# A change to a kernel

A Trainium2 kernel in raw Bass. Each change is traced through the code before it is run; then its result is given, and at the end why.

## The inputs

The reference program's inputs, by name, type and shape:

~~~text
x: float32 [4, 32, 128, 128]
L0_conv_filters: float32 [24, 2, 15, 15]
L0_conv_w1: float32 [32, 768]
L0_conv_b1: float32 [32]
L1_conv_weight: float32 [32, 32, 5, 5]
L2_conv_w1: float32 [32, 128]
L2_conv_b1: float32 [128]
L2_conv_w2: float32 [128, 288]
L2_conv_b2: float32 [288]
L3_conv_weights1: float32 [32, 32, 16, 16]
~~~

## The kernel

This version passes the check below. Parts that the changes do not touch are left out, as marked.

~~~python
import math
from contextlib import ExitStack
import numpy as np
import concourse.bass as bass
from concourse import mybir
from concourse.alu_op_type import AluOpType as ALU
F32 = mybir.dt.float32
F16 = mybir.dt.float16
ACT = mybir.ActivationFunctionType
AX = mybir.AxisListType
ABSMAX = bass.bass_isa.ReduceOp.absmax
B, C, H, W = 4, 32, 128, 128
P = 128
HR, WR = H // 2, W // 2
NPIX = HR * WR
SO = 24
KF = 15
M0 = 4 * SO
TINY = 1e-30
EPS = 1e-5
PADW = WR + 8
ROW = 2 * PADW
PROWS = HR + 7
IMG_RUN = HR * ROW
PLANE = PROWS * ROW + 8
QR = 16
QRUN = QR * ROW
NQ = HR // QR
# ... lines 29 to 34 stand in the diff
K2 = 6
TAPS = 9
TILES = {1: [(i, 7) for i in range(0, 63, 7)] + [(63, 2)],
# ... lines 38 to 56 stand in the diff
TT = NPIX // P
IBAS = 4
INVERSE = [(b, n) for n0, n1 in ((0, IBAS), (IBAS, NCH)) for b in range(B) for n in range(n0, n1)]
def build(nc, xt, xn, fw, w1, lw, v1, v2, w3, w3n, const, basis, ibasis, out):
    es = ExitStack()
    with es:
        def sb(name, shape, dt=F32, stack=es):
            return stack.enter_context(nc.sbuf_tensor(name, shape, dt))
        def sem(name):
            return es.enter_context(nc.semaphore(name))
        X = sb("X", [P, B * NPIX])
# ... lines 68 to 78 left out
        std = sb("std", [P, B])
        rstd = sb("rstd", [P, B])
        shift = sb("shift", [P, B])
# ... lines 82 to 93 stand in the diff
        HL = sb("HL", [P, HR, 2, PADW], F16)
        mv3 = sb("mv3", [P, B, 2])
        zero16 = sb("zero16", [P, P], F16)
# ... lines 97 to 110 stand in the diff
        s0.close()
        s1 = ExitStack()
        t32 = sb("t32", [P, NPIX], F32, s1)
        PH = sb("PH", [P, 2, 2, PR1, PC1], F16, s1)
# ... lines 115 to 143 left out
        xhl = sb("xhl", [P, 2, 2, B * P], F16, s4)
        xT = sb("xT", [P, 2, 2 * B * P], F16, s4)
        s4.close()
        prod = sb("prod", [P, B, C, 2 * C], F32, s3)
        prod0 = sb("prod0", [P, C, 2 * C], F32, s3)
# ... lines 149 to 155 stand in the diff
                for v in [hl_flat[:, 0:4 * CHUNK]]
                + [wload[:, i * 4 * CHUNK:(i + 1) * 4 * CHUNK] for i in range(IBAS - 1)]]
        bas = hl_flat[:, 4 * CHUNK:8 * CHUNK].bitcast(F16).rearrange("p (s h n) -> p s h n", s=4, h=2)
        pc = es.enter_context(nc.psum_tensor("pc", [P, 4, CHUNK], F32))
        py = es.enter_context(nc.psum_tensor("py", [P, 2, CHUNK], F32))
        pn = es.enter_context(nc.psum_tensor("pn", [P, CHUNK], F32))
# ... lines 162 to 168 stand in the diff
        def cc(name):
            at, n = CONST_AT[name]
            return cst[:, at:at + n]
        const_in = sem("const_in")
        xt0_in = [sem(f"xt0_in{h}") for h in range(2)]
        xt_in = sem("xt_in")
        fw_in = sem("fw_in")
        w1_in = sem("w1_in")
        lw_in = sem("lw_in")
        zeros_set = sem("zeros_set")
        zeros_out = sem("zeros_out")
        first_planes = [sem(f"first_planes{i}") for i in range(2)]
        planes_out = sem("planes_out")
# ... lines 182 to 187 stand in the diff
        wall_ready = sem("wall_ready")
        wrec_ready = sem("wrec_ready")
        w1_hi = sem("w1_hi")
        w1_split = sem("w1_split")
# ... lines 192 to 198 stand in the diff
        mag_done = sem("mag_done")
        maghl_done = sem("maghl_done")
        w1x_ready = sem("w1x_ready")
        mixed = sem("mixed")
        group_stat = sem("group_stat")
        x_stat = sem("x_stat")
        mag_hi = sem("mag_hi")
# ... lines 206 to 258 left out
        JOBS = [(1, b) for b in range(B)] + [(2, b) for b in range(B)]
        TILES_BEFORE = [sum(len(TILES[layer]) for layer, _ in JOBS[:k]) for k in range(2 * B + 1)]
        def reflect(engine, rows, link):
# ... lines 262 to 269 left out
            return engine.tensor_copy(rows[:, :, :, WR + 2], rows[:, :, :, 2])
        block = es.enter_context(nc.Block())
        @block.sync
        def _(sp):
            sp.dma_start(fws[:, :, :].rearrange("p g m -> p (g m)"), fw).then_inc(fw_in, 16)
            for h in range(2):
                part = slice(h * NPIX // 2, (h + 1) * NPIX // 2)
# ... lines 277 to 329 stand in the diff
            sp.wait_ge(y_out, NG + 1)
            sp.dma_start(v1s[:, :], v1).then_inc(v_in, 16)
            sp.dma_start(v2s[:, :, :].rearrange("p t m -> p (t m)"), v2).then_inc(v_in, 16)
# ... lines 333 to 338 left out
            for kt in range(2):
                sp.dma_start(WL[:, kt, 0, :], w3[kt]).then_inc(w3_in, 16)
                sp.dma_start(WL[:, kt, 1, :], w3n[kt]).then_inc(w3_in, 16)
# ... lines 342 to 347 left out
            for i, (b, n) in enumerate(INVERSE):
# ... lines 349 to 353 left out
                sp.dma_start(out[:, cols], X[:, cols]).then_inc(saved, 16)
            sp.wait_ge(saved, 16 * len(INVERSE))
        @block.gpsimd
        def _(gp):
            steps = [0]
            def link(ins):
                steps[0] += 1
                ins.then_inc(p_chain, 1)
                gp.wait_ge(p_chain, steps[0])
            nc.gpsimd.memset(zero16[:, :], 0.0).then_inc(zeros_set, 1)
            gp.wait_ge(fmax_ready, 1)
            nc.gpsimd.partition_all_reduce(fall[:, :], fmax[:, :], P, ABSMAX).then_inc(fall_ready, 1)
            for i in range(2):
# ... lines 367 to 372 stand in the diff
                hi = HL[:, :, 0, 4:4 + WR]
                lo = HL[:, :, 1, 4:4 + WR]
                link(nc.gpsimd.tensor_scalar(xb, xb, rstd[:, b:b + 1], shift[:, b:b + 1], ALU.mult, ALU.add))
                if b == 1:
                    for half in range(2):
                        gp.wait_ge(first_planes[half], 64)
                else:
                    gp.wait_ge(planes_out, 64 * (b - 1))
                link(nc.gpsimd.tensor_copy(hi, xb3))
                link(nc.gpsimd.tensor_tensor(lo, xb3, hi, ALU.subtract))
                for a in range(2):
                    for e in range(2):
# ... lines 385 to 393 stand in the diff
            link(nc.gpsimd.tensor_scalar(wl, wl, wrec[:, 1:2], None, ALU.mult))
            link(nc.gpsimd.tensor_copy(flat_h, wl))
            nc.gpsimd.tensor_tensor(lwl[:, :, :].rearrange("p s m -> p (s m)"), wl, flat_h,
                                    ALU.subtract).then_inc(lw_split, 1)
            gp.wait_ge(norm_ready, 3)
            for b in range(2):
                xb = X[:, b * NPIX:(b + 1) * NPIX]
                gp.wait_ge(xn_in[b], 16)
                link(nc.gpsimd.tensor_scalar(xb, xb, rstd[:, b:b + 1], shift[:, b:b + 1], ALU.mult, ALU.add))
                nc.gpsimd.tensor_tensor(xb, xb, xin[b], ALU.add).then_inc(x1_done, 1)
            def low_part(k):
                layer, b = JOBS[k]
                s = k % 2
                if k > 0:
                    gp.wait_ge(hi_done, 2 * (k + 1))
                    nc.gpsimd.tensor_tensor(PH[:, s, 1, 1:1 + HR, 1:1 + WR],
                                            t32[:, :].rearrange("p (r w) -> p r w", w=WR),
                                            PH[:, s, 0, 1:1 + HR, 1:1 + WR], ALU.subtract).then_inc(lo_done, 1)
                rows = PH[:, s, :, :, :]
                if k == 0 or k >= B + 2:
                    return
                if layer == 2:
# ... lines 416 to 418 left out
                    nc.gpsimd.memset(rows[:, :, :, 1 + WR:PC1], 0.0).then_inc(bordered, 1)
                    return
                gp.wait_ge(lo_done, k + 1)
                reflect(nc.gpsimd, rows, link).then_inc(bordered, 1)
            for k in range(2 * B):
                low_part(k)
            gp.wait_ge(w3_in, 64)
# ... lines 426 to 430 left out
            gp.wait_ge(w3max_ready, 1)
            nc.gpsimd.partition_all_reduce(w3all[:, :], w3max[:, :], P, ABSMAX).then_inc(w3all_ready, 1)
            gp.wait_ge(w3rec_ready, 1)
            flat = WW[:, :, :, :, :].rearrange("p k o t i -> p (k o t i)")
            nc.gpsimd.tensor_scalar(flat, flat, w3rec[:, 0:1], 0.5, ALU.mult, ALU.mult).then_inc(ww_ready, 1)
            gp.wait_ge(ww_ready, 1)
            gp.wait_ge(XX_ready, 1)
            for b in range(B):
                nc.gpsimd.tensor_tensor(
                    prod[:, b, :, :], WW[:, 1, :, :, :].rearrange("p o t i -> p o (t i)"),
                    XX[:, 1, b, :, :].rearrange("p t i -> p (t i)").unsqueeze(1).broadcast_to([P, C, 2 * C]),
                    ALU.mult).then_inc(prod_ready, 1)
        @block.scalar
        def _(act):
            def root(j, n):
                act.wait_ge(var_ready, j + 1)
# ... lines 447 to 454 stand in the diff
            act.wait_ge(wrec_ready, 1)
# ... lines 456 to 474 stand in the diff
                                     py[:, :, :].rearrange("p h n -> p (h n)"), ACT.Identity,
                                     bias=cc("b1"), scale=yscale[:, 0:1]).then_inc(y_out, 1)
# ... lines 477 to 534 left out
        def _(ve):
            steps = [0]
            def link(ins):
                steps[0] += 1
                ins.then_inc(v_chain, 1)
                ve.wait_ge(v_chain, steps[0])
# ... lines 541 to 551 left out
            def moments_of(mv, n):
                nc.vector.tensor_copy(mom[:, 0:n, 0], mv[:, 0:n, 0])
                link(nc.vector.tensor_tensor(mom[:, 0:n, 1], mv[:, 0:n, 0], mv[:, 0:n, 0], ALU.mult))
                nc.vector.tensor_tensor(mom[:, 0:n, 1], mom[:, 0:n, 1], mv[:, 0:n, 1], ALU.add).then_inc(moments, 1)
            def finish_norm(j, n, done=None, first=0):
# ... lines 557 to 561 left out
                nc.vector.tensor_scalar(var[:, 0:n], var[:, 0:n], 0.0, EPS, ALU.max, ALU.add).then_inc(var_ready, 1)
# ... lines 563 to 567 left out
                else:
                    ins.then_inc(done, 1)
            nc.vector.memset(zpad[:, :], 0.0).then_inc(zeros_set, 1)
            link(nc.vector.memset(HL[:, :, :, :].rearrange("p r h w -> p (r h w)").bitcast(F32), 0.0))
            ve.wait_ge(fw_in, 16)
            nc.vector.tensor_reduce(fmax[:, :], fws[:, :, :].rearrange("p g (x s) -> p s (g x)", s=SO),
                                    AX.X, ALU.max, apply_absolute_value=True).then_inc(fmax_ready, 1)
            batch_stats(0, xt0_in)
            aggregate(mv, 1)
            moments_of(mv, 1)
# ... lines 578 to 585 stand in the diff
                nc.vector.tensor_tensor(HL[:, rows, 1, 4:4 + WR],
                                        norm0[:, part].rearrange("p (r w) -> p r w", w=WR),
                                        HL[:, rows, 0, 4:4 + WR], ALU.subtract).then_inc(staged, 1)
# ... lines 589 to 622 stand in the diff
            for hi, lo, src in moves:
# ... lines 624 to 630 stand in the diff
            for i, v in enumerate(by_kind(w1max[:, :, :])):
                last = nc.vector.tensor_scalar(v, v, fcol[:, i:i + 1], None, ALU.mult)
            link(last)
            nc.vector.tensor_reduce(wmax[:, 0:1], w1max[:, :, :].rearrange("p q u -> p (q u)"), AX.X,
                                    ALU.max).then_inc(wmax_ready, 1)
            ve.wait_ge(wall_ready, 1)
            link(nc.vector.tensor_scalar(yscale[:, :], wall[:, 0:1], TINY, None, ALU.max))
# ... lines 638 to 676 stand in the diff
                    nc.vector.bn_stats(bst[:, bass.ds(g * 2 + i, 1), :].rearrange("p o s -> p (o s)"),
                                       X[:, bass.ds(g * (2 * CHUNK) + i * CHUNK, CHUNK)]).then_inc(group_stat, 1)
            ve.wait_ge(wrec_ready, 1)
            for i, (hi, lo, w) in enumerate(zip(by_kind(w1hl[:, :, 0, :]), by_kind(w1hl[:, :, 1, :]), by_kind(w1s))):
                ve.wait_ge(w1_hi, i + 1)
                last = nc.vector.scalar_tensor_tensor(lo, w, w1col[:, i:i + 1], hi, ALU.mult, ALU.subtract)
            last.then_inc(w1_split, 1)
            powers(0, 0, 0)
            powers(0, 0, 1)
            split(0, 0, 0)
            powers(0, 0, 2)
# ... lines 688 to 693 stand in the diff
                        if run == 1:
                            for b in range(1, B):
                                nc.vector.bn_stats(
                                    bstx[:, bass.ds(cq + (b - 1) * NCH, 1), :].rearrange("p o s -> p (o s)"),
                                    X[:, bass.ds(cq * CHUNK + b * NPIX, CHUNK)]).then_inc(x_stat, 1)
                    group_stats(g)
                if run == 0:
                    ve.wait_ge(xt_in, 16 * (B - 1) * NCH)
                elif run == 1:
# ... lines 703 to 705 left out
                    ve.wait_ge(lw_in, 16)
# ... lines 707 to 719 left out
                elif run == XSUM + 2:
# ... lines 721 to 723 left out
                    moments_of(mv, 1)
                elif run == XSUM + 3:
# ... lines 726 to 734 stand in the diff
                    powers(g, CQ - 1, s + 3)
            ve.wait_ge(y_out, NG + 1)
            ve.wait_ge(norm_ready, job(0) + 1)
            nc.vector.tensor_scalar(t32[:, :], X[:, 0:NPIX], rstd[:, 0:1], shift[:, 0:1],
                                    ALU.mult, ALU.add).then_inc(hi_done, 1)
            ve.wait_ge(hi_done, 2)
            nc.vector.tensor_tensor(PH[:, 0, 1, 1:1 + HR, 1:1 + WR], t32[:, :].rearrange("p (r w) -> p r w", w=WR),
                                    PH[:, 0, 0, 1:1 + HR, 1:1 + WR], ALU.subtract).then_inc(lo_done, 1)
# ... lines 743 to 748 left out
            def x1(b):
# ... lines 750 to 752 left out
                nc.vector.tensor_tensor(xb, xb, xin[b % 2], ALU.add).then_inc(x1_done, 1)
# ... lines 754 to 762 left out
            def normalise(k):
                ve.wait_ge(hi_done, 2 * k)
                finish_norm(job(k), 1, norm_ready)
                if JOBS[k][0] == 2:
                    ve.wait_ge(norm_ready, job(k) + 1)
                    nc.vector.tensor_scalar(pool[:, 0:1], pn[:, 2:3], rstd[:, 0:1], shift[:, 0:1],
                                            ALU.mult, ALU.add).then_inc(pool_ready, 1)
            def hidden(b):
# ... lines 771 to 773 left out
                nc.vector.tensor_scalar(hid[:, :], pw[:, 8:9], cc("vb1"), 0.0, ALU.add, ALU.max).then_inc(hid_ready, 1)
# ... lines 775 to 795 left out
            def evict(k, i0, i1):
# ... lines 797 to 799 left out
                for i in range(i0, i1):
# ... lines 801 to 805 left out
                    acc = bank(i)[:, 0:n * cols].rearrange("p (r w) -> p r w", w=cols)
                    todo = []
                    for at, size, a, e in parts:
                        lo, hi = max(w0 - a, 0), min(w0 + n - a, HR)
# ... lines 810 to 817 left out
            def x3_stats(k, i):
                at = JOBS[k][1] * NPIX + i * CHUNK
                ve.wait_ge(tile_out, FREE + TILES_BEFORE[k] + i + 2)
                return nc.vector.bn_stats(bst[:, i, :], X[:, at:at + CHUNK])
            for k in range(2 * B):
                tiles = len(TILES[JOBS[k][0]])
# ... lines 824 to 880 left out
            for sgn in range(2):
                tab = sinw if sgn else cosw
                for g in range(4):
                    for kt in range(2):
                        gk = G[:, kt, :].rearrange("p (b c) -> p b c", b=B)
                        acc = pc[:, 2 * sgn + kt, :].rearrange("p (b g c) -> p b g c", b=B, g=4)
# ... lines 887 to 925 left out
            def add(i):
# ... lines 927 to 929 left out
                nc.vector.scalar_tensor_tensor(xc, pc[:, i % 4, :], oscale[:, 0:1], xc,
                                               ALU.mult, ALU.add).then_inc(inv_out, 1)
# ... lines 932 to 939 left out
        def _(pe):
            nc.tensor.sem_inc(conv_done, AHEAD)
            nc.tensor.sem_inc(tile_out, FREE)
            nc.tensor.sem_inc(mixed, 1)
# ... lines 944 to 951 left out
                                           start=True, stop=True)
                ins.then_inc(group_sums, 1)
# ... lines 954 to 1023 stand in the diff
                    for s in range(BODY):
                        step(g, 0, s, first=True)
                    with pe.Fori(1, CQ - 1) as cq:
                        for s in range(BODY):
                            step(g, cq, s)
                    for s in range(BODY):
# ... lines 1030 to 1045 left out
            def window_sum(k, to, row, rows, done=True):
                layer, b = JOBS[k]
                nx, cols = (3, WR + 1) if layer == 1 else (3, WR)
                total, mm = 3 * (K1 if layer == 1 else K2), 0
                for s in range(total // 3):
                    sy, sx = s // nx, s % nx
                    if layer == 1:
                        hi, lo = lwh[:, s, :], lwl[:, s, :]
                    else:
                        hi, lo = W2h[:, b % 2, s, :], W2l[:, b % 2, s, :]
# ... lines 1056 to 1060 left out
            def tiles(k, first, n):
# ... lines 1062 to 1067 left out
                rows, cols = (7, WR + 1) if layer == 1 else (8, WR)
                at = first % 4
                freed = FREE + at + 1 + ((TILES_BEFORE[k - 1] + 4 if k else -6) if first < 4 else TILES_BEFORE[k])
                with pe.Fori(0, n) as i:
                    pe.wait_ge(tile_out, i + freed)
# ... lines 1073 to 1081 left out
            def hidden_sum(b):
# ... lines 1083 to 1085 left out
                nc.tensor.matmul(pw[:, 8:9], v1s[:, :], pool[0:C, 0:1], start=True, stop=True).then_inc(hid_sum, 1)
# ... lines 1087 to 1148 left out
            for i, (b, n) in enumerate(INVERSE):
# ... lines 1150 to 1153 left out
                mm = 0
# ... lines 1155 to 1160 left out
def _const_columns():
    widths = [("group", P), ("channel", P), ("ident", P), ("mirror", 4 * P), ("taps", TAPS * 4 * K2), ("chan", C),
              ("cosw", 8), ("sinw", 8), ("cos", 8), ("sin", 8), ("one", 1), ("b1", 1), ("vb1", 1), ("vb2", TAPS)]
    at, where = 0, {}
# ... lines 1165 to 1168 left out
CONST_AT, CONST_COLS = _const_columns()
# ... lines 1170 to 1199 left out
def _bases():
# ... lines 1201 to 1207 left out
    basis = parts.reshape(2, 4 * P, TT, P).transpose(2, 3, 0, 1).reshape(TT, P, 2 * 4 * P)
    ibasis = parts.reshape(2, 4, P, NCH, CHUNK).transpose(3, 2, 0, 1, 4).reshape(NCH, P, 2 * 4 * CHUNK)
    return np.ascontiguousarray(basis), np.ascontiguousarray(ibasis)
def _phases(v):
    v = v.reshape(B, C, HR, 2, WR, 2).transpose(3, 5, 1, 0, 2, 4)
    return np.ascontiguousarray(v).reshape(P, B * NPIX)
# ... lines 1214 to 1220 stand in the diff
                for e in range(2):
                    dx, dy = i - a, 8 * kt + j - e
                    if 0 <= dx < KF and 0 <= dy < KF:
                        out[p, kt, :, a, e, :] = f[:, :, dy, dx].T
    return out.reshape(P, 4 * M0)
def _mix(w):
# ... lines 1227 to 1242 stand in the diff
    for a in range(2):
        for e in range(2):
            for sy in range(3):
# ... lines 1246 to 1256 left out
def kernel(x, L0_conv_filters, L0_conv_w1, L0_conv_b1, L1_conv_weight, L2_conv_w1, L2_conv_b1, L2_conv_w2,
# ... lines 1258 to 1266 left out
    for name, (at, n) in CONST_AT.items():
# ... lines 1268 to 1270 left out
    arrays = {
# ... lines 1272 to 1277 left out
        "v2": np.ascontiguousarray(np.tile(np.asarray(L2_conv_w2).reshape(P, C, TAPS).transpose(0, 2, 1),
# ... lines 1279 to 1294 left out
~~~

## The check

Each version is built for the chip and then run in the instruction-level simulator with its race detector on. The run must end, and the outputs must be finite and agree with the reference within bounds. A version can fail by a data race, a semaphore race, a deadlock, NaN or inf, wrong values, a read of memory that it has not written, or a refusal by the build. The simulator fills memory that was never written with NaN and refuses most reads of bytes that still belong to an earlier tile.

## Change 1, to the kernel above

~~~diff
--- before.py
+++ after.py
@@ -29,6 +29,7 @@
 NG = B * NQ
 SLOTS = 4
 CQ = C // SLOTS
+HROWS = QR // 2
 CHUNK = 512
 NCH = NPIX // CHUNK
 K1 = 9
@@ -38,19 +39,13 @@
          2: [(i, 8) for i in range(0, 64, 8)] + [(64, 1)]}
 PR1, PC1 = HR + 3, WR + 4
 MODES = 16
-NPAIR = C // 2
-STEPS = 3 * NPAIR
-BODY = 3 * SLOTS // 2
-OUTPUTS = [[[(0, 64)], [(64, 32)]],
-           [[(0, 48), (72, 16)], [(88, 8), (48, 24)]]]
-REACH = [[[0, 1, 2], [2, 3]],
-         [[0, 1, 3], [2, 3]]]
-UNITS = 16
-ROUNDS = [(1, [(0, 0), (0, 1), (0, 2), (1, 2)]),
-          (4, [(2, 0), (2, 1), (2, 2), (3, 2)]),
-          (5, [(1, 0), (1, 1), (4, 0), (4, 1)]),
-          (5, [(3, 0), (3, 1), (5, 0), (5, 1)])]
-MAGS = 5
+PARTS = 3
+BODY = 2 * PARTS
+STEPS = CQ * BODY
+UNITS = 8
+MAGS = 6
+COPIES = 4
+FIRST = (0, 21, HR)
 HALVES = 2
 AHEAD = HALVES * BODY
 FREE = 10
@@ -82,12 +77,11 @@
         fmax = sb("fmax", [P, SO])
         fall = sb("fall", [P, SO])
         frec = sb("frec", [P, SO])
-        frow = sb("frow", [1, 4 * SO])
-        frows = sb("frows", [1, 4, P])
-        fcol = sb("fcol", [P, 4])
+        frows = sb("frows", [1, 2, P])
+        fcol = sb("fcol", [P, 2])
         wmax = sb("wmax", [P, 2])
         w1max = sb("w1max", [P, CQ, UNITS])
-        w1col = sb("w1col", [P, 4])
+        w1col = sb("w1col", [P, 2])
         wall = sb("wall", [P, 2])
         wrec = sb("wrec", [P, 2])
         wload = sb("wload", [P, (IBAS - 1) * 4 * CHUNK])
@@ -97,14 +91,13 @@
         s0 = ExitStack()
         norm0 = sb("norm0", [P, NPIX], F32, s0)
         s0.close()
-        sq = sb("sq", [P, 2, 2, CHUNK], F32, s0)
+        sq = sb("sq", [P, 2, CHUNK], F32, s0)
         power = sb("power", [P, 2, CHUNK], F32, s0)
         mag = sb("mag", [P, 2, CHUNK], F32, s0)
-        powc = sb("powc", [P, 2, CHUNK], F32, s0)
-        mhl = sb("mhl", [P, 2, 6, CHUNK], F16, s0)
-        patch = sb("patch", [P, SLOTS, QR, 2, PADW], F16, s0)
+        mhl = sb("mhl", [P, 2, MAGS, CHUNK], F16, s0)
+        patch = sb("patch", [P, 2, SLOTS, HROWS, 2, PADW], F16, s0)
         fws = sb("fws", [P, 4, M0], F32, s0)
-        fwx = sb("fwx", [P, 2, 2, 384], F16, s0)
+        fwx = sb("fwx", [P, 2, 2, 2, M0], F16, s0)
         w1hl = sb("w1hl", [P, CQ, 2, UNITS * C], F16, s0)
         w1x = sb("w1x", [P, 2, UNITS, C], F16, s0)
         zpad = sb("zpad", [P, PLANE - IMG_RUN - 3 * ROW + 8], F16, s0)
@@ -149,7 +142,7 @@
         s3.close()
         def by_kind(v):
             n = v.shape[2] // UNITS
-            return [v[:, :, u0 * n:u1 * n] for u0, u1 in ((0, 6), (6, 12), (12, 14), (14, 16))]
+            return [v[:, :, u0 * n:u1 * n] for u0, u1 in ((0, 4), (4, 8))]
         hl_flat = HL[:, :, :, :].rearrange("p r h w -> p (r h w)").bitcast(F32)
         xin = [hl_flat[:, 0:NPIX], wload[:, 0:NPIX]]
         ibas = [v.bitcast(F16).rearrange("p (h m n) -> p h m n", h=2, m=4)
@@ -162,7 +155,7 @@
         pw = es.enter_context(nc.psum_tensor("pw", [P, CHUNK], F32))
         w1s = wload[:, 0:CQ * UNITS * C].rearrange("p (q n) -> p q n", q=CQ)
         py16 = py[:, :, :].bitcast(F16)
-        planes = nc.dram_tensor("planes", [P, 4, PLANE], F16)
+        planes = nc.dram_tensor("planes", [P, 4, COPIES, PLANE], F16)
         planes_ap = planes.ap()
         def bank(i):
             return pc[:, i % 4, :] if i < 8 else py[:, i - 8, :]
@@ -182,6 +175,7 @@
         fmax_ready = sem("fmax_ready")
         fall_ready = sem("fall_ready")
         frow_ready = sem("frow_ready")
+        zeros0_out = sem("zeros0_out")
         fcol_ready = sem("fcol_ready")
         fw_split = sem("fw_split")
         wmax_ready = sem("wmax_ready")
@@ -192,7 +186,7 @@
         lw_split = sem("lw_split")
         first_hi = sem("first_hi")
         staged = sem("staged")
-        patch_in = [sem(f"patch_in{i}") for i in range(SLOTS)]
+        patch_in = [sem(f"patch_in{i}") for i in range(2 * SLOTS)]
         conv_done = sem("conv_done")
         square_done = sem("square_done")
         power_done = sem("power_done")
@@ -277,53 +271,67 @@
                 sp.dma_start(X[:, part], xt[:, part]).then_inc(xt0_in[h], 16)
             sp.dma_start(cst[:, :], const).then_inc(const_in, 16)
             sp.dma_start(wload[:, 0:CQ * UNITS * C], w1).then_inc(w1_in, 16)
-            sp.wait_ge(zeros_set, 2)
-            for pr in range(2):
-                for pcol in range(2):
-                    plane = 2 * pr + pcol
-                    top = (4 - pr) * ROW - pcol
-                    end = top + IMG_RUN
-                    sp.dma_start(planes_ap[:, plane, 0:top], zpad[:, 0:top]).then_inc(zeros_out, 16)
-                    sp.dma_start(planes_ap[:, plane, end:PLANE], zpad[:, 0:PLANE - end]).then_inc(zeros_out, 16)
-            for half in range(2):
-                sp.wait_ge(staged, half + 1)
-                rows = slice(half * HR // 2, (half + 1) * HR // 2)
+            def zero_borders(c0, c1, done):
+                for plane in range(4):
+                    top = (4 - plane // 2) * ROW - plane % 2
+                    end = top + IMG_RUN - (COPIES - 1)
+                    for first, n in ((0, top), (end, PLANE - end)):
+                        sp.dma_start(planes_ap[c0:c1, plane, :, first:first + n],
+                                     zpad[c0:c1, 0:n].unsqueeze(1).broadcast_to([c1 - c0, COPIES, n])
+                                     ).then_inc(done, 16)
+            def copies_of(b, plane, at, n):
+                return bass.AP(planes, (b * C * 4 + plane) * COPIES * PLANE + at,
+                               [[4 * COPIES * PLANE, C], [PLANE - 1, COPIES], [1, n]])
+            def stage_first(part):
+                sp.wait_ge(staged, part + 1)
+                r0, r1 = FIRST[part:part + 2]
                 for a in range(2):
                     for e in range(2):
                         plane = 2 * (1 - a) + (1 - e)
-                        at = (3 + a) * ROW - (1 - e) + half * IMG_RUN // 2
                         g = 2 * a + e
-                        sp.dma_start(planes_ap[0:C, plane, at:at + IMG_RUN // 2],
-                                     HL[32 * g:32 * g + 32, rows, :, :].rearrange("p r h w -> p (r h w)")
-                                     ).then_inc(first_planes[half], 16)
-            sp.wait_ge(zeros_out, 16 * 8)
-            for b, q0, q1 in [(0, 0, 1), (0, 1, NQ)] + [(b, 0, NQ) for b in range(1, B)]:
+                        src = HL[32 * g:32 * g + 32, r0:r1, :, :].rearrange("p r h w -> p (r h w)")
+                        sp.dma_start(copies_of(0, plane, (3 + a) * ROW - (1 - e) + r0 * ROW, (r1 - r0) * ROW),
+                                     src.unsqueeze(1).broadcast_to([C, COPIES, (r1 - r0) * ROW])
+                                     ).then_inc(first_planes[part], 16)
+            def patches(b, q, cq):
+                for half in range(2):
+                    sp.wait_ge(conv_done, q * (2 * STEPS) + cq * (2 * BODY) + (2 * (b * NQ * STEPS + PARTS * (half + 1))))
+                    for s in range(SLOTS):
+                        src = bass.AP(planes, cq * (SLOTS * 4 * COPIES * PLANE) + q * QRUN
+                                      + ((b * C + s) * 4 * COPIES * PLANE + half * HROWS * ROW),
+                                      [[PLANE, 4 * COPIES], [ROW, 8], [1, HROWS * ROW]])
+                        sp.dma_start(patch[:, half, s, :, :, :].rearrange("p r h w -> p (r h w)"), src
+                                     ).then_inc(patch_in[half * SLOTS + s], 16)
+            def later_inputs(cq):
+                for later in range(1, B):
+                    sp.dma_start(X[:, bass.ds(cq * CHUNK + later * NPIX, CHUNK)],
+                                 xt[:, bass.ds(cq * CHUNK + later * NPIX, CHUNK)]).then_inc(xt_in, 16)
+            sp.wait_ge(zeros_set, 2)
+            zero_borders(0, C, zeros0_out)
+            sp.wait_ge(zeros0_out, 16 * 8)
+            stage_first(0)
+            sp.wait_ge(first_planes[0], 64)
+            patches(0, 0, 0)
+            stage_first(1)
+            zero_borders(C, P, zeros_out)
+            with sp.Fori(1, CQ) as cq:
+                patches(0, 0, cq)
+                later_inputs(cq)
+            later_inputs(0)
+            sp.wait_ge(w1_split, 1)
+            sp.dma_start(wload[:, 0:K1 * P], lw).then_inc(lw_in, 16)
+            for b, q0 in [(0, 1)] + [(b, 0) for b in range(1, B)]:
                 if b == 0:
-                    sp.wait_ge(first_planes[q0], 64)
+                    sp.wait_ge(first_planes[1], 64)
                 else:
                     sp.wait_ge(planes_out, b * 64)
                 if b == B - 1:
                     sp.dma_start(xin[0], xn[:, 0:NPIX]).then_inc(xn_in[0], 16)
                     sp.wait_ge(lw_split, 1)
                     sp.dma_start(xin[1], xn[:, NPIX:2 * NPIX]).then_inc(xn_in[1], 16)
-                with sp.Fori(q0, q1) as q:
+                with sp.Fori(q0, NQ) as q:
                     with sp.Fori(0, CQ) as cq:
-                        for s in range(SLOTS):
-                            sp.wait_ge(conv_done, q * (HALVES * STEPS) + cq * (HALVES * BODY)
-                                       + (HALVES * (b * NQ * STEPS + 3 * (s // 2 - 1)) + AHEAD))
-                            for plane in range(4):
-                                src = bass.AP(planes, cq * (SLOTS * 4 * PLANE) + q * QRUN
-                                              + ((b * C + s) * 4 * PLANE + plane * PLANE),
-                                              [[ROW, 8], [1, 4], [1, QRUN]])
-                                dst = patch[32 * plane:32 * plane + 32, s, :, :, :].rearrange("p r h w -> p (r h w)")
-                                sp.dma_start(dst, src).then_inc(patch_in[s], 16)
-                        if (b, q0) == (0, 0):
-                            for later in range(1, B):
-                                sp.dma_start(X[:, bass.ds(cq * CHUNK + later * NPIX, CHUNK)],
-                                             xt[:, bass.ds(cq * CHUNK + later * NPIX, CHUNK)]).then_inc(xt_in, 16)
-                if (b, q0) == (0, 0):
-                    sp.wait_ge(w1_split, 1)
-                    sp.dma_start(wload[:, 0:K1 * P], lw).then_inc(lw_in, 16)
+                        patches(b, q, cq)
             for b in range(2, B):
                 sp.wait_ge(x1_done, b - 1)
                 sp.dma_start(xin[b % 2], xn[:, b * NPIX:(b + 1) * NPIX]).then_inc(xn_in[b % 2], 16)
@@ -367,6 +375,7 @@
                 gp.wait_ge(wmax_ready, i + 1)
                 nc.gpsimd.partition_all_reduce(wall[:, i:i + 1], wmax[:, i:i + 1], P, ABSMAX).then_inc(wall_ready, 1)
             gp.wait_ge(norm_ready, 2)
+            gp.wait_ge(zeros_out, 16 * 8)
             for b in range(1, B):
                 xb = X[:, b * NPIX:(b + 1) * NPIX]
                 xb3 = xb.rearrange("p (r w) -> p r w", w=WR)
@@ -385,9 +394,10 @@
                         plane = 2 * (1 - a) + (1 - e)
                         at = (3 + a) * ROW - (1 - e)
                         g = 2 * a + e
-                        gp.dma_start(planes_ap[b * C:(b + 1) * C, plane, at:at + IMG_RUN],
-                                     HL[32 * g:32 * g + 32, :, :, :].rearrange("p r h w -> p (r h w)")
-                                     ).then_inc(planes_out, 16)
+                        to = bass.AP(planes, (b * C * 4 + plane) * COPIES * PLANE + at,
+                                     [[4 * COPIES * PLANE, C], [PLANE - 1, COPIES], [1, IMG_RUN]])
+                        gp.dma_start(to, HL[32 * g:32 * g + 32, :, :, :].rearrange("p r h w -> p (r h w)")
+                                     .unsqueeze(1).broadcast_to([C, COPIES, IMG_RUN])).then_inc(planes_out, 16)
             gp.wait_ge(lw_scale, 1)
             wl = wload[:, 0:K1 * P]
             flat_h = lwh[:, :, :].rearrange("p s m -> p (s m)")
@@ -447,8 +457,8 @@
                 nc.scalar.activation(std[:, 0:n], var[:, 0:n], ACT.Sqrt).then_inc(std_ready, 1)
             root(0, 1)
             act.wait_ge(norm_ready, 1)
-            for half in range(2):
-                rows = slice(half * HR // 2, (half + 1) * HR // 2)
+            for part in range(2):
+                rows = slice(*FIRST[part:part + 2])
                 nc.scalar.activation(HL[:, rows, 0, 4:4 + WR],
                                      X[:, 0:NPIX].rearrange("p (r w) -> p r w", w=WR)[:, rows, :], ACT.Identity,
                                      bias=shift[:, 0:1], scale=rstd[:, 0:1]).then_inc(first_hi, 1)
@@ -456,19 +466,14 @@
             for i, (to, w) in enumerate(zip(by_kind(w1hl[:, :, 0, :]), by_kind(w1s))):
                 nc.scalar.activation(to, w, ACT.Identity, scale=w1col[:, i:i + 1]).then_inc(w1_hi, 1)
             def square(t, k):
-                for i in range(HALVES):
-                    act.wait_ge(conv_done, t * HALVES + (i + 1 + AHEAD))
-                    acc = pc[:, 2 * (k % 2) + i, :]
-                    nc.scalar.activation(sq[:, k % 2, i, :], acc, ACT.Square)
-                    nc.scalar.activation(acc, acc, ACT.Square).then_inc(square_done, 1)
+                act.wait_ge(conv_done, t * 2 + (1 + AHEAD))
+                nc.scalar.activation(sq[:, k % 2, :], pc[:, 2 * (k % 2), :], ACT.Square)
+                act.wait_ge(conv_done, t * 2 + (2 + AHEAD))
+                imag = pc[:, 2 * (k % 2) + 1, :]
+                nc.scalar.activation(imag, imag, ACT.Square).then_inc(square_done, 1)
             def root_of(t, k):
-                if k % BODY == 2:
-                    return
-                act.wait_ge(power_done, t * HALVES + HALVES)
-                if k % BODY == 5:
-                    nc.scalar.activation(powc[:, :, :], powc[:, :, :], ACT.Sqrt).then_inc(mag_done, 1)
-                else:
-                    nc.scalar.activation(mag[:, k % 2, :], power[:, k % 2, :], ACT.Sqrt).then_inc(mag_done, 1)
+                act.wait_ge(power_done, t + 1)
+                nc.scalar.activation(mag[:, k % 2, :], power[:, k % 2, :], ACT.Sqrt).then_inc(mag_done, 1)
             def group_out(g):
                 act.wait_ge(mixed, g * CQ + (CQ + 1))
                 nc.scalar.activation(X[:, bass.ds(g * (2 * CHUNK), 2 * CHUNK)],
@@ -578,8 +583,8 @@
             finish_norm(0, 1, norm_ready)
             ve.wait_ge(norm_ready, 1)
             for half in range(2):
-                rows = slice(half * HR // 2, (half + 1) * HR // 2)
-                part = slice(half * NPIX // 2, (half + 1) * NPIX // 2)
+                rows = slice(*FIRST[half:half + 2])
+                part = slice(FIRST[half] * WR, FIRST[half + 1] * WR)
                 link(nc.vector.tensor_scalar(norm0[:, part], X[:, part], rstd[:, 0:1], shift[:, 0:1],
                                              ALU.mult, ALU.add))
                 ve.wait_ge(first_hi, half + 1)
@@ -589,34 +594,23 @@
             ve.wait_ge(fall_ready, 1)
             link(nc.vector.tensor_scalar(fall[:, :], fall[:, :], TINY, None, ALU.max))
             link(nc.vector.reciprocal(frec[:, :], fall[:, :]))
-            for i in range(4):
-                last = nc.vector.tensor_copy(frow[0:1, i * SO:(i + 1) * SO], fall[0:1, :])
-            link(last)
-            for half in range(2):
-                for c4 in range(2):
-                    n = 32 if c4 else 64
-                    to = frows[0:1, 2 * c4 + half, :].rearrange("o (c m) -> o c m", m=n)
-                    at = 0
-                    for first, run in OUTPUTS[half][c4]:
-                        last = nc.vector.tensor_copy(
-                            to[:, :, at:at + run],
-                            frow[0:1, first:first + run].unsqueeze(1).broadcast_to([1, P // n, run]))
-                        at += run
+            nc.vector.tensor_copy(frows[0:1, 0, :].rearrange("o (c m) -> o c m", m=16),
+                                  fall[0:1, 0:16].unsqueeze(1).broadcast_to([1, 8, 16]))
+            last = nc.vector.tensor_copy(frows[0:1, 1, :].rearrange("o (c m) -> o c m", m=8),
+                                         fall[0:1, 16:SO].unsqueeze(1).broadcast_to([1, 16, 8]))
             last.then_inc(frow_ready, 1)
             link(nc.vector.tensor_tensor(
                 fws[:, :, :].rearrange("p g (x s) -> p (g x) s", s=SO),
                 fws[:, :, :].rearrange("p g (x s) -> p (g x) s", s=SO),
                 frec[:, :].unsqueeze(1).broadcast_to([P, 16, SO]), ALU.mult))
-            fw4 = fws[:, :, :].rearrange("p (k r) m -> p k r m", k=2)
+            fw4 = fws[:, :, :].rearrange("p (k r) (x s) -> p k r x s", k=2, s=SO)
             moves = []
-            for at, (half, c4) in ((0, (0, 0)), (128, (1, 0)), (256, (0, 1)), (320, (1, 1))):
-                n, off = 32 if c4 else 64, 0
-                for first, run in OUTPUTS[half][c4]:
-                    for kt in range(2):
-                        hi, lo = [fwx[:, part, kt, at:at + 2 * n].rearrange("p (r m) -> p r m", r=2)
-                                  [:, :, off:off + run] for part in range(2)]
-                        moves.append((hi, lo, fw4[:, kt, :, first:first + run]))
-                    off += run
+            for kt in range(2):
+                for ri in range(2):
+                    for at, first, n in ((0, 0, 16), (64, 16, 8)):
+                        hi, lo = [fwx[:, part, kt, ri, at:at + 4 * n].rearrange("p (x s) -> p x s", x=4)
+                                  for part in range(2)]
+                        moves.append((hi, lo, fw4[:, kt, ri, :, first:first + n]))
             for hi, lo, src in moves:
                 last = nc.vector.tensor_copy(hi, src)
             link(last)
@@ -624,7 +618,7 @@
                 last = nc.vector.tensor_tensor(lo, src, hi, ALU.subtract)
             last.then_inc(fw_split, 1)
             ve.wait_ge(fcol_ready, 1)
-            link(nc.vector.tensor_copy(fcol[:, :], pw[:, 0:4]))
+            link(nc.vector.tensor_copy(fcol[:, :], pw[:, 0:2]))
             ve.wait_ge(w1_in, 16)
             link(nc.vector.tensor_reduce(w1max[:, :, :], w1s.rearrange("p q (u m) -> p q u m", m=C), AX.X, ALU.max,
                                          apply_absolute_value=True))
@@ -638,39 +632,22 @@
             link(nc.vector.reciprocal(wrec[:, 0:1], yscale[:, :]))
             nc.vector.tensor_scalar(w1col[:, :], fcol[:, :], wrec[:, 0:1], None, ALU.mult).then_inc(wrec_ready, 1)
             def powers(g, cq, k):
-                for i in range(HALVES):
-                    ve.wait_ge(square_done, g * (HALVES * STEPS) + cq * (HALVES * BODY) + (HALVES * k + i + 1))
-                    acc = pc[:, 2 * (k % 2) + i, :]
-                    squares = sq[:, k % 2, i, :]
-                    if k % 3 < 2:
-                        last = nc.vector.tensor_tensor(power[64 * i:64 * i + 64, k % 2, :], acc[0:64, :],
-                                                       squares[64:128, :], ALU.add)
-                    else:
-                        for j in range(2):
-                            ch = 2 * (k // 3 % 2) + j
-                            last = nc.vector.tensor_tensor(powc[32 * ch:32 * ch + 32, i, :], acc[64 * j:64 * j + 32, :],
-                                                           squares[64 * j + 32:64 * j + 64, :], ALU.add)
-                    last.then_inc(power_done, 1)
+                ve.wait_ge(square_done, g * STEPS + cq * BODY + (k + 1))
+                nc.vector.tensor_tensor(power[:, k % 2, :], pc[:, 2 * (k % 2) + 1, :], sq[:, k % 2, :],
+                                        ALU.add).then_inc(power_done, 1)
             def split(g, cq, k):
-                body = g * CQ + cq
-                if k % BODY == 2:
-                    ve.wait_ge(mixed, body + 1)
-                    nc.vector.tensor_copy(w1x[:, :, :, :].rearrange("p h u m -> p (h u m)"),
-                                          w1hl[:, bass.ds(cq, 1), :, :].rearrange("p o h n -> p (o h n)")
-                                          ).then_inc(w1x_ready, 1)
-                    return
-                if k % BODY == 1:
-                    ve.wait_ge(mixed, body + 1)
-                if k % BODY == 5:
-                    src, tile, n = powc[:, :, :], 4, 2
-                else:
-                    src, tile, n = mag[:, k % 2:k % 2 + 1, :], k % BODY // 3 * 2 + k % 3, 1
-                done = body * MAGS + (k // BODY * MAGS + (1, 2, 0, 3, 4, 5)[k % BODY])
+                tile = k % BODY
+                done = g * STEPS + cq * BODY + (k + 1)
                 ve.wait_ge(mag_done, done)
-                nc.vector.tensor_copy(mhl[:, 0, tile:tile + n, :], src).then_inc(mag_hi, 1)
+                nc.vector.tensor_copy(mhl[:, 0, tile, :], mag[:, k % 2, :]).then_inc(mag_hi, 1)
                 ve.wait_ge(mag_hi, done)
-                nc.vector.tensor_tensor(mhl[:, 1, tile:tile + n, :], src, mhl[:, 0, tile:tile + n, :],
+                nc.vector.tensor_tensor(mhl[:, 1, tile, :], mag[:, k % 2, :], mhl[:, 0, tile, :],
                                         ALU.subtract).then_inc(maghl_done, 1)
+            def mixing_weights(g, cq):
+                ve.wait_ge(mixed, g * CQ + cq + 1)
+                nc.vector.tensor_copy(w1x[:, :, :, :].rearrange("p h u m -> p (h u m)"),
+                                      w1hl[:, bass.ds(cq, 1), :, :].rearrange("p o h n -> p (o h n)")
+                                      ).then_inc(w1x_ready, 1)
             def group_stats(g):
                 ve.wait_ge(y_out, g + 2)
                 for i in range(2):
@@ -688,6 +665,7 @@
             for run, (g0, g1) in enumerate(RUNS):
                 with ve.Fori(g0, g1) as g:
                     with ve.Fori(0, CQ) as cq:
+                        mixing_weights(g, cq)
                         for s in range(BODY):
                             split(g, cq, s + 1)
                             powers(g, cq, s + 3)
@@ -726,9 +704,11 @@
                     finish_norm(job(0), 1, norm_ready)
             g = NG - 1
             with ve.Fori(0, CQ - 1) as cq:
+                mixing_weights(g, cq)
                 for s in range(BODY):
                     split(g, cq, s + 1)
                     powers(g, cq, s + 3)
+            mixing_weights(g, CQ - 1)
             for s in range(BODY - 1):
                 split(g, CQ - 1, s + 1)
                 if s < BODY - 3:
@@ -954,70 +934,57 @@
             pe.wait_ge(const_in, 16)
             stats(0, 1)
             pe.wait_ge(frow_ready, 1)
-            for i in range(4):
+            for i in range(2):
                 last = nc.tensor.matmul(pw[:, i:i + 1], frows[0:1, i, :], cc("one")[0:1, :], start=True, stop=True)
             last.then_inc(fcol_ready, 1)
             pe.wait_ge(fw_split, 1)
             pe.wait_ge(zeros_set, 2)
-            def reached(rounds):
-                return {(t % 2, REACH[t % 2][t // 4][i]) for _, products in rounds for t, i in products}
-            def conv(k, quad, freed=None):
-                pair, kind = k // 3, k % 3
-                slot = [(2 * pair + j) % SLOTS for j in range(2)]
-                if kind == 0:
-                    for j in range(2):
-                        pe.wait_ge(patch_in[slot[j]], quad * 64 + 64)
-                for i in range(HALVES):
-                    if freed is not None:
-                        pe.wait_ge(power_done, freed + (i + 1))
-                    if kind < 2:
-                        tiles = [(0, P, slot[i], kind, 128 * kind)]
-                    else:
-                        tiles = [(64 * j, 64, slot[j], i, 256 + 64 * i) for j in range(2)]
+            def conv(k, body, freed=None):
+                half, part = k // PARTS % 2, k % PARTS
+                if part == 0:
+                    for s in range(SLOTS):
+                        pe.wait_ge(patch_in[half * SLOTS + s], body * 16 + 16)
+                if freed is not None:
+                    pe.wait_ge(power_done, freed)
+                for ri in range(2):
                     mm = 0
                     for kt in range(2):
                         for wt, h in ((0, 0), (0, 1), (1, 0)):
-                            for at, n, sl, half, w in tiles:
+                            for s in range(SLOTS):
                                 last = nc.tensor.matmul(
-                                    pc[at:at + n, 2 * (k % 2) + i, :], fwx[:, wt, kt, w:w + n],
-                                    patch[:, sl, 8 * half:8 * half + 8, h, 4 * kt:4 * kt + WR],
-                                    start=(mm == 0), stop=(mm == 5))
+                                    pc[32 * s:32 * s + 32, 2 * (k % 2) + ri, :],
+                                    fwx[:, wt, kt, ri, 32 * part:32 * part + 32],
+                                    patch[:, half, s, :, h, 4 * kt:4 * kt + WR], start=(mm == 0), stop=(mm == 5))
                             mm += 1
                     last.then_inc(conv_done, 1)
             def mix(g, cq, k, first=False, final=False):
-                body = g * CQ + cq
+                half, part = k // PARTS, k % PARTS
+                if part == 0:
+                    return
                 if first and k == 1:
                     pe.wait_ge(y_out, g + 1)
                 if k == 1:
-                    pe.wait_ge(w1x_ready, body + 1)
-                if k in (1, 4, 5):
-                    pe.wait_ge(maghl_done, body * MAGS + {1: 2, 4: 4, 5: 5}[k])
-                for r, (step, products) in enumerate(ROUNDS):
-                    if step != k:
-                        continue
-                    for wt, h in ((0, 0), (0, 1), (1, 0)):
-                        for tile, i in products:
-                            half, c4 = tile % 2, tile // 4
-                            phase = REACH[half][c4][i]
-                            unit = 12 + 2 * half + i if c4 else 6 * half + 3 * (tile // 2) + i
-                            opens = first and (half, phase) not in reached(ROUNDS[:r])
-                            closes = final and (half, phase) not in reached(ROUNDS[r + 1:])
-                            last = nc.tensor.matmul(py[32 * phase:32 * phase + 32, half, :], w1x[:, wt, unit, :],
-                                                    mhl[:, h, tile, :], start=opens and wt == h == 0,
-                                                    stop=closes and wt == 1)
-                if k == 5:
+                    pe.wait_ge(w1x_ready, g * CQ + cq + 1)
+                pe.wait_ge(maghl_done, g * STEPS + cq * BODY + (k + 1))
+                for wt, h in ((0, 0), (0, 1), (1, 0)):
+                    for phase in range(4):
+                        tile = 3 * half + (2 if part == 2 else phase // 2)
+                        unit = 4 * (part - 1) + phase
+                        last = nc.tensor.matmul(py[32 * phase:32 * phase + 32, half, :], w1x[:, wt, unit, :],
+                                                mhl[:, h, tile, :], start=first and part == 1 and wt == h == 0,
+                                                stop=final and part == 2 and wt == 1)
+                if k == BODY - 1:
                     last.then_inc(mixed, 1)
             def zeros(to, start, stop):
                 return nc.tensor.matmul(to, zero16[:, :], zero16[:, :].unsqueeze(1).broadcast_to([P, 4, P]),
                                         start=start, stop=stop)
             def step(g, cq, s, ahead=True, first=False, final=False):
                 if ahead:
-                    conv(s + 3, g * CQ + cq + (s + 3) // BODY,
-                         g * (HALVES * STEPS) + cq * (HALVES * BODY) + HALVES * (s + 1))
+                    conv(s + 3, g * CQ + cq + (s + 3) // BODY, g * STEPS + cq * BODY + (s + 2))
                 mix(g, cq, s, first, final)
             conv(0, 0)
             conv(1, 0)
-            conv(2, 0, 0)
+            conv(2, 0, 1)
             pe.wait_ge(w1_split, 1)
             for run, (g0, g1) in enumerate(RUNS):
                 with pe.Fori(g0, g1) as g:
@@ -1214,7 +1181,7 @@
 def _filters(f):
     out = np.zeros((P, 2, 2, 2, 2, SO), f.dtype)
     for p in range(P):
-        i2, plane, j2 = p // 4 % 8, p // 32, p % 4
+        i2, plane, j2 = p % 8, p // 32, p // 8 % 4
         i, j = 2 * i2 + plane // 2, 2 * j2 + plane % 2
         for kt in range(2):
             for a in range(2):
@@ -1227,16 +1194,16 @@
     one = np.zeros((C, 4, SO, 4, C), w.dtype)
     for g in range(4):
         one[:, g, :, g, :] = w.reshape(C, C, SO).transpose(1, 2, 0)
-    one = one.reshape(CQ, SLOTS, M0, 4, C)
+    one = one.reshape(CQ, SLOTS, 4, SO, 4, C)
     out = np.empty((P, CQ, UNITS, C), w.dtype)
-    unit = 0
-    for channels, half, c4 in [(slice(2 * p, 2 * p + 2), half, 0) for half in range(2) for p in range(2)] + \
-            [(slice(0, 4), half, 1) for half in range(2)]:
-        outputs = np.concatenate([np.arange(first, first + n) for first, n in OUTPUTS[half][c4]])
-        rows = one[:, channels][:, :, outputs].reshape(CQ, P, 4, C)
-        for phase in REACH[half][c4]:
-            out[:, :, unit] = rows[:, :, phase].transpose(1, 0, 2)
-            unit += 1
+    for unit in range(UNITS):
+        phase = unit % 4
+        if unit < 4:
+            first = 2 * (phase // 2)
+            rows = one[:, :, first:first + 2, 0:16, phase]
+        else:
+            rows = one[:, :, :, 16:SO, phase]
+        out[:, :, unit] = rows.reshape(CQ, P, C).transpose(1, 0, 2)
     return out.reshape(P, CQ * UNITS * C)
 def _blocks(w):
     out = np.zeros((2, 2, C, 3, 3, 2, 2, C), w.dtype)
~~~

### Trace

**Step 1. Hunks.**
- Constants: HROWS=8, PARTS=3, BODY=6, STEPS=48, UNITS=8, MAGS=6, COPIES=4, FIRST=(0,21,64).
- Tiles: frow and powc go. frows, fcol, w1col, sq, fwx, w1hl and w1x shrink. patch becomes [P,2,4,8,2,72].
- `planes` gains a copies axis. `zeros0_out` is new and patch_in has eight semaphores.
- SP: zero_borders, copies_of, stage_first, patches and later_inputs are new.
- Pool: a zeros_out wait and four-copy stores. ACT: part rows, square, root_of.
- Vector: staging slices, frows, fwx moves, powers, split, mixing_weights. PE: conv, mix, step. Host: _filters, _mix.

**Step 2. DRAM geometry.** ROW=144, PLANE=71·144+8=10232, IMG_RUN=9216. `[PLANE - 1, COPIES]` puts the data of copy c at [top−c, top−c+9216). Zeros cover [0,top) and [top+9213, PLANE). Copy 3 ends exactly at top+9213 and copy 0 overwrites three zeros, so no gap remains. The largest zero runs are 576 (plane 0) and 10232−9644=588 (plane 3). zpad holds 592, so both fit.

**Step 3. Do zeros and data race, since they overlap?** For image 0, `sp.wait_ge(zeros0_out, 16 * 8)` comes before stage_first(0), and 4 planes × 2 DMAs × 16 = 128. For later images Pool executes `gp.wait_ge(zeros_out, 16 * 8)` before its stores. Both waits ask for the full total of their DMAs, which the Trainium skill's page on DMA makes the point where all data has landed.

**Step 4. Is the early patch read inside the first 21 rows?** In patches(0,0,·) the furthest byte position is 1152 + 7·144 + 1152 = 3312 elements. Part 0 ends earliest on plane 3, copy 3: 431−3+21·144=3452. Twenty rows would give 3308, just short, but 21 suffice. Part 1 writes from 3452 on, disjoint from the reads. The loop from q=1 has `sp.wait_ge(first_planes[1], 64)`. The last q reads to 6912+3312=10224, under 10232. Later images wait for planes_out.

**Step 5. Patch layout.** `[[PLANE, 4 * COPIES], [ROW, 8], [1, ...]]` gives partition = plane·32 + copy·8 + row. _filters uses `p % 8, p // 32, p // 8 % 4`, which is the same order. The 16×8×1152 source against a 128×1152 destination has 147456 elements on each side.

**Step 6. Patch reuse.** For body n, half h the wait is 12n+6(h+1). conv_done starts at 12. After body n−1, half h it is 12+12(n−1)+6(h+1), the same number. Body 0 asks 6 and 12, both met by the sem_inc. A middle one, n=8, h=1, asks 108 = 12+84+12. The last, n=127, h=1, asks 1536. conv waits `body * 16 + 16` on one semaphore per half and slot, with only one DMA in flight on each. At k=6..8, k//3%2=0 and the body rises by one.

**Step 7. PSUM.** Each conv writes four 32-partition outputs per bank, real in 2(k%2), imaginary one above. `start=(mm == 0)` fires once per quadrant. The Trainium skill's PSUM page clears bits per bank and quadrant, so these groups stay independent. conv(s+3) waits power_done s+2, which covers step s+1, the bank pair's former user. conv(2,0,1) waits for step 0. ACT touches a bank only after its own conv_done count, and powers starts after square_done, so no two engines meet in a bank. powers has one PSUM input and one SBUF input, both from partition 0.

**Step 8. sq, power, mag.** conv k already needs power k−2, so square k may overwrite sq. split(k−2) waits mag_done k−1 before powers(k) rewrites power. root_of(k) waits for powers(k), behind split(k−2) on Vector's strict FIFO.

**Step 9. Is mhl tile 0 overwritten while mix reads it?** split(6) has no mixed wait. It needs mag 6, hence conv(6), which PE issues at s=3 after mix(1), the sole reader of tile 0. Matmuls complete in program order, so the read is finished. Tiles 1..5 are written after mixing_weights, whose wait on `g * CQ + cq + 1` covers the previous body. It protects w1x as well.

**Step 10. Deadlock at mixing_weights(n)?** PE must finish step 5 of body n−1: conv(8) needs seven powers (done at s=3) and mix(5) needs six splits (s=4). Vector's powers(8) needs conv(8), issued ahead of mix(5). No cycle appears. The ACT loop around root_of is not printed. At start, SP feeds body 0 before its loop, and conv(2) needs power 0, which needs w1 (loaded earlier) and w1_split.

**Step 11. Mixing algebra.** fwx columns 0:32 hold phases 0,1 × 16 filters, 32:64 phases 2,3, 64:96 four phases × 8. Units 0–3 take rows `first:first + 2, 0:16`, matching tile phase//2; units 4–7 take 16:24, matching tile 2. mix(1) waits 2, mix(2) 3, mix(4) 5, mix(5) 6 in maghl_done. Start fires at k=1 for half 0 and k=4 for half 1. frows repeats 16 and 8 values, each filling 128, and by_kind splits 4/4 to match fcol.

**Step 12. Aliases.** norm0 spans 16384 bytes. It now covers sq, power, mag (12288) and 4096 of mhl. Does a patch DMA hit it while part 1 is still being staged? patch starts at 24576, so no. mhl is written later by Vector itself, behind its own `link` waits issued after staging, and sq follows conv(0), which waits fw_split, issued after staging. t32 and PH now overlay mhl, patch and w1hl differently; the last mixing precedes `y_out, NG + 1`, on which t32's writer waits. The unprinted tiles after PH cannot be judged, but the region only shrank.

**Step 13. Remaining inputs.** later_inputs runs for cq 1..7 and then 0: 24 DMAs, matching 16·3·8. lw still waits w1_split before overwriting w1s. HL for image 1 still waits both first_planes.

**Step 14. Weighing.** No fault followed from the printed lines. The riskiest new access is the patch read beside stage_first(1); `FIRST = (0, 21, HR)` closes it, 3312 against 3452. Remaining risk lies in unprinted ACT order and overlays. The version is expected to pass.

Verdict before the run: it passes the check (chance of passing: 85 in 100).

### Result

The version passed the check. It also gave the right result on a Trainium2 chip.

## Why change 1 passed

A near version produced NaN or inf:

~~~text
NonfiniteError: planes has 16 nan elements, 0.010850694444444444%
~~~

From that version to this one:

~~~diff
--- before.py
+++ after.py
@@ -46,5 +46,5 @@
 MAGS = 6
 COPIES = 4
-FIRST = (0, 20, HR)
+FIRST = (0, 21, HR)
 HALVES = 2
 AHEAD = HALVES * BODY
~~~

The first patch reads start when only part 0 of image 0 is in `planes`: `sp.wait_ge(first_planes[0], 64)` is followed by `patches(0, 0, 0)`, before `stage_first(1)`. For half 1, the last partition row of each copy reads up to HROWS·ROW + 7·ROW + HROWS·ROW = 1152+1008+1152 = 3312, exclusive. Each copy starts one element earlier, and plane 3 starts at 431. With `FIRST = (0, 21, HR)` the shortest copy ends at 428+3024 = 3452, so every element is written and waited for.

The near version differs only in `FIRST = (0, 20, HR)`. Plane 3's copies 0 to 3 then end at 3311, 3310, 3309 and 3308, leaving 1+2+3+4 = 10 elements unwritten. Plane 2's end at 3312, 3311, 3310 and 3309, leaving 0+1+2+3 = 6. Planes 0 and 1 start at 576 and 575 and reach past 3312. The total is 16, and 16 of 128·1152 = 147456 elements is the message's 0.010850694%. The failing access is therefore likely a half-1 patch DMA of one channel.

The extent rule comes from the code's access patterns; the NaN fill comes from the check. The near version on a chip is not run.

The trace in hindsight. Step 4 decided it: it compared the read end 3312 with the part-0 end 3452, and it also gave 3308 for twenty rows, four elements short, which the near run bears out. Steps 10 and 12 leaned on lines not printed, the order of the ACT loop and the tiles after PH. The simulator pass shows no deadlock or overlay fault there in that run, and the separate chip run gave the right result. No second fault was named.

To carry over. When a staged store is split so that reads can start after its first part, compute the furthest element of the earliest read, with its row and half offsets, and compare it with the shortest shifted copy's end in that part, not with the row count alone.
